# A change to a kernel

A Trainium2 kernel in raw Bass. Each change is traced through the code before it is run; then its result is given, and at the end why.

## The inputs

From the reference program:

~~~python
kernel_name = 'mk_rec_standalone_d1_rec_r8_ea7a4e'
_drawn_inputs = setup_inputs
def setup_inputs(seed: int=0):
    np.random.seed(seed)
    _w = jnp.asarray
    def _rec_inputs():
        import jax
        import jax.numpy as jnp
        _rk = jax.random.key(seed)
        r_input = -0.000520686 + 1.00062 * jax.random.normal(jax.random.fold_in(_rk, 1), (512, 64, 16), jnp.float32)
        return r_input
    r_input = _rec_inputs()
    def _L0_rec_setup():
        import jax, jax.numpy as jnp
        import numpy as np
        BATCH, FIELDS, EMBED = (256, 64, 16)
        LAYERS = [128, 128, 128]
        key = jax.random.key(seed)
        ks = jax.random.split(key, 7)
        inp = {'input': jax.random.normal(ks[0], (BATCH, FIELDS, EMBED), dtype=jnp.float32)}
        in_ch = [FIELDS * FIELDS, FIELDS * LAYERS[0], FIELDS * LAYERS[1]]
        for i, (cin, cout) in enumerate(zip(in_ch, LAYERS)):
            scale = 1.0 / np.sqrt(cin)
            inp[f'W{i}'] = jax.random.uniform(ks[1 + 2 * i], (cout, cin), jnp.float32, -scale, scale)
            inp[f'b{i}'] = jax.random.uniform(ks[2 + 2 * i], (cout,), jnp.float32, -scale, scale)
        return inp
    _L0_rec_all = _L0_rec_setup()
    _L0_rec_in = {k: v for k, v in _L0_rec_all.items() if k in ('W0', 'b0', 'W1', 'b1', 'W2', 'b2')}
    del _L0_rec_all
    return {'r_input': r_input, 'L0_rec_W0': _L0_rec_in['W0'], 'L0_rec_b0': _L0_rec_in['b0'], 'L0_rec_W1': _L0_rec_in['W1'], 'L0_rec_b1': _L0_rec_in['b1'], 'L0_rec_W2': _L0_rec_in['W2'], 'L0_rec_b2': _L0_rec_in['b2']}
def setup_inputs(seed=0):
    import zlib
    import numpy as np
    out = dict(_drawn_inputs(seed))
    spreads = {}
    factors = {}
    for name, (base, spread) in spreads.items():
        noise = np.random.default_rng([zlib.crc32(name.encode()), seed]).standard_normal(out[name].shape)
        drawn = base * np.exp(spread * noise) if base else spread * noise
        out[name] = jnp.asarray(drawn.astype(out[name].dtype))
    for name, factor in factors.items():
        out[name] = (out[name] * factor).astype(out[name].dtype)
    return out
~~~

## The kernel

This version passes the check below. Parts that the changes do not touch are left out, as marked.

~~~python
from contextlib import ExitStack
import concourse.bass as bass
from concourse import mybir
F32 = mybir.dt.float32
F32R = mybir.dt.float32r
ALU = mybir.AluOpType
ACT = mybir.ActivationFunctionType
AX = mybir.AxisListType
B, F, D = 512, 64, 16
O = 128
P = 128
L = 3
TILE_B = P // D
HALF = P // 2
HALF_B = TILE_B // 2
TILES = 4
GROUP = TILES * P
GROUP_B = TILES * TILE_B
GROUPS = B // GROUP_B
QUARTERS = 4
QG = GROUPS // QUARTERS
QB = B // QUARTERS
ZT = F // 4 + 1
ZLAST = F // 2
ZCOPIES = 3
UPPER_LOWER, LOWER_UPPER = slice(ZLAST, 2 * ZLAST), slice(2 * ZLAST, 3 * ZLAST)
ZSLOTS = 6
PARTED = tuple(range(1, 15, 2))
WHOLE = tuple(t for t in range(ZT - 1) if t not in PARTED)
PN = len(PARTED)
ZHSLOTS = 2
CF = 4
CHUNK = CF * O
CHUNKS = F // CF
YB = 4
HELPED = (1, 4, 7, 10, 13)
HN = len(HELPED)
SUMMED = tuple(c for c in range(CHUNKS) if c not in HELPED)
SCALED = (3, 9, 15)
SCALED_LAST = (3, 9, 12)
LAST_TILES = (GROUPS - 1) * TILES
HSLOTS = 3
POOL_STEPS = HN + 1
LAYER2_AT = 12
OWN_AT = 11
GRAM = HALF_B * F
QUARTER_PARTS = 8
W_PARTS = 8
QUARTER_AT = [CHUNKS + 2 + k for k in range(QUARTER_PARTS)]
LOWER_AT = 4
SUM_AT = 6
TURN_AT = LAYER2_AT + CHUNKS
LOWER_AFTER = 2
ROWS_AT = (34, 40, 46)
W2_AT = 14
PAIR_SHIFTS = 8
W1_AHEAD = 2
W1_FIRST = 6
EARLY = slice(0, P)
LATER = slice(P, GROUP)
LSLOTS = 8
W2_LOAD_AT = [k * 3 // 2 for k in range(W_PARTS)]
LATER_AT = [3 + t * 11 // ZT for t in range(ZT)]
LATER_LEFT_PARTS_AT, LATER_LEFT_LOWER_AT = LATER_AT[-1] - 2, LATER_AT[-1] - 1
LATER_UPPER_AT = LATER_AT[-1] + 1
LATER_LOWER_AT = LATER_AT[-1] + 1
LATER_PRODUCTS = (6, (0, 1, 4, 3, 3))
AHEAD_AT = [9 + t * 46 // (ZT - 1) for t in range(ZT)]
LEFT_PARTS_AT = AHEAD_AT[-1] - 5
LEFT_LOWER_AT = AHEAD_AT[-1] - 4
SPLIT_AT = AHEAD_AT[-1] + 1
AHEAD_FIRST_AT = [24 + t * 31 // (ZT - 1) for t in range(ZT)]
LATER_PARTED_AT = [{t: LATER_AT[t] - k for t in PARTED} for k in (2, 1)]
PARTED_FIRST_AT = [{AHEAD_FIRST_AT[t] - k: t for t in PARTED} for k in (6, 4)]
PARTED_AT = [{AHEAD_AT[t] - k: t for t in PARTED} for k in (6, 4)]
PRODUCTS_FIRST_AT = ((0, 0, 0, 0, 0), (2, 1, 1, 1, 2), (2, 1, 2, 1, 2), (2, 0, 0, 0, 0))
PRODUCTS_AT = ((2, 1, 1, 1, 1), (1, 1, 1, 1, 1), (1, 1, 1, 1, 1), (1, 0, 0, 0, 0))
def zslot(t):
    return t % ZSLOTS
def layer2_at(n, j):
    return LAYER2_AT + 2 if n == 0 and j == 1 else LAYER2_AT
def last_in(t, slots):
    return max(range(t % slots, ZT, slots))
def cin_kernel(nc, x, w0, b0, w1, b1, w2, b2, out):
    with ExitStack() as ctx:
        def sb(name, shape, dt=F32):
            return ctx.enter_context(nc.sbuf_tensor(name, shape, dt))
        def ps(name, shape):
            return ctx.enter_context(nc.psum_tensor(name, shape, F32))
        def sem(name):
            return ctx.enter_context(nc.semaphore(name))
        w1h = sb("w1h", [P, CHUNKS, CHUNK], F32R)
        w1l = sb("w1l", [P, CHUNKS, CHUNK], F32R)
        w2t = sb("w2t", [P, F, O])
        gram = sb("gram", [P, F, QB])
        w0t = sb("w0t", [P, len(WHOLE), O])
        w0h = sb("w0h", [P, PN, O], F32R)
        w0l = sb("w0l", [P, PN, O], F32R)
        w0left = sb("w0left", [P, O], F32R)
        z = sb("z", [P, ZSLOTS, GROUP])
        zh = sb("zh", [P, ZHSLOTS, GROUP], F32R)
        zl = sb("zl", [P, ZHSLOTS, GROUP], F32R)
        zleft = sb("zleft", [P, GROUP], F32R)
        xg = sb("xg", [P, GROUP])
        x1h = sb("x1h", [P, GROUP], F32R)
        x1l = sb("x1l", [P, GROUP], F32R)
        x0t = sb("x0t", [P, TILES, F])
        bd = sb("bd", [P, 2, GRAM + HALF_B])
        acc = sb("acc", [P, 2, CF, O])
        prod = sb("prod", [P, HSLOTS, CF, O])
        pacc = sb("pacc", [P, CF, O])
        x2 = sb("x2", [P, 2, O])
        ident = sb("ident", [P, P])
        own = sb("own", [P, TILE_B])
        own_half = sb("own_half", [P, HALF_B])
        b0c = sb("b0c", [P, 1])
        b2c = sb("b2c", [P, 1])
        b0d = sb("b0d", [P, 1])
        b2d = sb("b2d", [P, 1])
        b1r = sb("b1r", [P, O])
        sums = sb("sums", [P, L, B])
        sums0, sums1 = sums[:, 0], sums[:, 1]
        sums2_from_1 = sums[:].rearrange("p l b -> p (l b)")[:, 2 * B - QB:]
        w1raw = w2t[:].rearrange("p f o -> p (f o)")
        w2raw = gram[:].rearrange("p f b -> p (f b)")
        zfirst = [prod[:, i] for i in range(HSLOTS)] + [acc[:, 0]]
        zflat = z[:].rearrange("p t n -> p (t n)")
        zlater = [zflat[:, k * (GROUP - P):(k + 1) * (GROUP - P)] for k in range(LSLOTS)]
        xraw = zflat[0:GROUP_B, 0:2 * F * D]
        w0raw = w2raw[:, 0:F * F]
        zturned = zflat[:, ZSLOTS * GROUP - (ZT - 1) * P:]
        scratch = sums[:].rearrange("p l b -> p (l b)")
        xturned, zturned_left = scratch[:, 0:2 * F], scratch[:, 2 * F:2 * F + ZCOPIES * ZLAST]
        w0pair, w0pair_left = w2raw[:, F * O - (ZT - 1) * P:], scratch[:, 4 * F:4 * F + ZCOPIES * ZLAST]
        outs = zflat[:, 0:(B // P) * L * O].rearrange(
            "p (r n) -> p r n", r=B // P)
        y = [ps(f"y{i}", [P, CHUNK]) for i in range(YB)]
        l0 = ps("l0", [P, GROUP])
        l2p = ps("l2p", [P, 2, CHUNK])
        xt = ps("xt", [P, TILES, F])
        l2 = xt[:].rearrange("p t f -> p (t f)")[:, 0:QB]
        w0_loaded = sem("w0_loaded")
        w1_loaded = sem("w1_loaded")
        w2_loaded = sem("w2_loaded")
        bias_loaded = sem("bias_loaded")
# ... lines 146 to 176 left out
        xt_made = sem("xt_made")
        x0t_made = sem("x0t_made")
        own_made = sem("own_made")
        bd_made = sem("bd_made")
        early_turned = sem("early_turned")
        early_z_made = sem("early_z_made")
        early_left_made = sem("early_left_made")
        early_left_lowered = sem("early_left_lowered")
        early_l0_made = sem("early_l0_made")
        x1h_made = sem("x1h_made")
        x1l_made = sem("x1l_made")
        l0_used = sem("l0_used")
        y_made = sem("y_made")
        acc_step = sem("acc_step")
        prod_made = sem("prod_made")
        y_scaled = sem("y_scaled")
        pool_step = sem("pool_step")
        x2_made = sem("x2_made")
        l2p_made = sem("l2p_made")
        l2p_used = sem("l2p_used")
        l2_made = sem("l2_made")
        l2_used = sem("l2_used")
        sums_made = sem("sums_made")
        turned = sem("turned")
        outs_made = sem("outs_made")
        stored = sem("stored")
        W0_STEPS = -(-ZT // 4)
        W0_ORDER = (0, 1, 2, 4, 3)
        def w0_bank(r):
            return r % YB
        def pair_steps(r):
            return 3 * min(r + 1, W0_STEPS - 1) + (1 if r < W0_STEPS - 2 else 2) if r < W0_STEPS - 1 else 3 * (W0_STEPS - 2) + 2
        def whole_weights(r):
            return w0pair[:, 4 * r * O:4 * (r + 1) * O]
        def weights(to, r, rows, of=None):
            if r < W0_STEPS - 1:
                tiles = [t for t in PARTED if t // 4 == r]
                i, step = PARTED.index(tiles[0]), tiles[-1] - tiles[0] if len(tiles) > 1 else 1
                of = y[w0_bank(r)][:] if of is None else of
                return to[:, i:i + len(tiles), :], of.rearrange("p (t o) -> p t o", o=O)[
                    :, tiles[0] % 4:tiles[-1] % 4 + 1:step, :]
            return w0left[rows, :], y[w0_bank(r)][rows, 0:O]
        def z_rows(t):
            return P if t < ZT - 1 else ZCOPIES * ZLAST
        def in_last(tile):
            return isinstance(tile, int) and tile >= LAST_TILES
        def scaled_in(tile):
            return SCALED_LAST if in_last(tile) else SCALED
        def add_steps(scaled, upto):
            return sum(1 if c in scaled else CF for c in SUMMED if c <= upto)
        SN = add_steps(SCALED, CHUNKS)
        def added_before(tile):
            if in_last(tile):
                return SN * LAST_TILES + SN + add_steps(SCALED_LAST, CHUNKS) * (tile - LAST_TILES)
            return SN * tile + SN
        def added(tile, c):
            return added_before(tile) + add_steps(scaled_in(tile), c)
        def tile_added(tile):
            return added_before(tile + 1)
        def scaled_at(tile, c):
            before = len(SCALED) * tile
            if in_last(tile):
                before = len(SCALED) * LAST_TILES + len(SCALED_LAST) * (tile - LAST_TILES)
            return before + scaled_in(tile).index(c) + 1
        def x2_ready(tile):
            return tile + 3
        def layer2_ready(tile):
            return tile + 3
        def pool_at(tile, step):
            return POOL_STEPS * tile + (POOL_STEPS + 1 + step)
        FIRST, LAST = slice(0, TILES - 1), slice(TILES - 1, TILES)
        def columns(tiles):
            return slice(tiles.start * P, tiles.stop * P)
        def groups(engine, body):
            body(0, "first")
            for n in range(1, GROUPS - 1):
                body(n, "inner")
            body(GROUPS - 1, "last")
        block = ctx.enter_context(nc.Block())
        @block.sync
        def _(sp):
            def slot_free(n, t):
                if t in PARTED:
                    sp.wait_ge(zl_made, PN * n + PARTED.index(t) + 1)
                else:
                    sp.wait_ge(z_used, ZT * n + t + 1)
            def copies(t, to, cols, loaded):
                shift = 2 * t
                if t < ZT - 1:
                    for half in range(2):
                        sp.dma_start(to[half * F:(half + 1) * F, :],
                                     xg[shift + half:shift + half + F, cols]).then_inc(loaded, 16)
                else:
                    rows = z_rows(t)
                    sp.dma_start(to[0:rows, :], xg[shift:shift + rows, cols]).then_inc(loaded, 32)
            def first_front():
                sp.dma_start(b0c[:], b0.rearrange("(p a) -> p a", a=1)).then_inc(bias_loaded, 16)
                sp.dma_start(b2c[:], b2.rearrange("(p a) -> p a", a=1)).then_inc(bias_loaded, 16)
                sp.dma_start(b1r[:], b1.rearrange("(a o) -> a o", a=1).to_broadcast((P, O))).then_inc(bias_loaded, 16)
                sp.wait_ge(xturned_made, 1)
                for k in range(W_PARTS):
                    part = slice(k * F * O // W_PARTS, (k + 1) * F * O // W_PARTS)
                    sp.dma_start(w1raw[:, part], w1[:, part]).then_inc(w1_loaded if k < W1_FIRST else w1_rest_loaded, 16)
                sp.wait_ge(x_made, 1)
                sp.wait_ge(w1_loaded, 16 * W1_FIRST)
                for t in range(ZT):
                    if t >= LSLOTS:
                        slot_free(0, t - LSLOTS)
                    if t == 2:
                        sp.wait_ge(early_turned, W0_STEPS)
                    copies(t, zlater[t % LSLOTS], LATER, later_loaded[t % LSLOTS])
            def front(n):
                sp.wait_ge(z_made, ZT * n)
                sp.wait_ge(xt_made, n)
                for half in range(2):
                    sp.dma_start(xg[half * F:(half + 1) * F, :].rearrange("f (b d) -> f b d", d=D),
                                 x[n * GROUP_B:(n + 1) * GROUP_B].rearrange("b f d -> f b d")).then_inc(xg_loaded, 16)
                sp.wait_ge(xg_loaded, 32 * n)
                if n == 1:
                    sp.wait_ge(z_used, ZT)
                for t in range(ZT):
                    if t >= ZSLOTS:
                        slot_free(n, t - ZSLOTS)
                    elif n > 1:
                        slot_free(n - 1, last_in(t, ZSLOTS))
                    copies(t, z[:, zslot(t), :], slice(0, GROUP), b_loaded[zslot(t)])
            first_front()
            for n in range(1, GROUPS):
                front(n)
            for r in range(B // P):
                sp.wait_ge(outs_made, r + 1)
                sp.dma_start(out[r * P:(r + 1) * P, :], outs[:, r, :]).then_inc(stored, 16)
            sp.wait_ge(stored, 16 * (B // P))
        def zin(n, t):
            return zlater[t % LSLOTS] if n == 0 else z[:, zslot(t), :]
        @block.gpsimd
        def _(pool):
            pool.sem_inc(pool_step, POOL_STEPS + 1)
            pool.sem_inc(x2_made, 2)
            nc.gpsimd.memset(ident[:], 0.0)
            nc.gpsimd.memset(own[:], 1.0).then_inc(ones_set, 1)
            pool.wait_ge(ones_set, 1)
            nc.gpsimd.affine_select(out=ident[:], in_=ident[:], compare_op=ALU.not_equal, fill=1.0, base=0,
                                    pattern=[[-1, P]], channel_multiplier=1).then_inc(ident_made, 1)
            nc.gpsimd.affine_select(out=own[:], in_=own[:], compare_op=ALU.is_ge, fill=0.0, base=0,
                                    pattern=[[-D, TILE_B]], channel_multiplier=1).then_inc(ones_set, 1)
            pool.wait_ge(ones_set, 2)
            nc.gpsimd.affine_select(out=own[:], in_=own[:], compare_op=ALU.is_ge, fill=0.0, base=D - 1,
                                    pattern=[[D, TILE_B]], channel_multiplier=-1).then_inc(consts_made, 1)
            nc.gpsimd.memset(w2raw[:, F * F:(F + F // 2) * F], 0.0).then_inc(w0_spare_set, 1)
            def product(n, t):
                rows, to = z_rows(t), zin(n, t)
                cols = LATER if n == 0 else slice(0, GROUP)
                if n == 0:
                    pool.wait_ge(later_loaded[t % LSLOTS], 32 * (t // LSLOTS + 1))
                else:
                    of_group = len(range(zslot(t), ZT, ZSLOTS))
                    pool.wait_ge(b_loaded[zslot(t)], 32 * (of_group * (n - 1) + t // ZSLOTS + 1))
                nc.gpsimd.tensor_tensor(to[0:rows, :], to[0:rows, :], xg[0:rows, cols], ALU.mult).then_inc(z_made, 1)
            def add_products(tile, h):
                pool.wait_ge(prod_made, HN * tile + (HN + h + 1))
                pool.wait_ge(pool_step, pool_at(tile, h - 1))
                if h == 1:
                    pool.wait_ge(x2_made, x2_ready(tile - 1))
                    nc.gpsimd.tensor_tensor(pacc[:], prod[:, 0], prod[:, 1], ALU.add).then_inc(pool_step, 1)
                else:
                    nc.gpsimd.tensor_tensor(pacc[:], pacc[:], prod[:, h % HSLOTS], ALU.add).then_inc(pool_step, 1)
            def combine(tile, slot):
                pool.wait_ge(acc_step, tile_added(tile))
                pool.wait_ge(pool_step, pool_at(tile, HN - 1))
                nc.gpsimd.tensor_tensor(pacc[:], pacc[:], acc[:, slot], ALU.add).then_inc(pool_step, 1)
                pool.wait_ge(pool_step, pool_at(tile, HN))
                nc.gpsimd.tensor_tensor(pacc[:, 0:2], pacc[:, 0:2], pacc[:, 2:4], ALU.add).then_inc(pool_step, 1)
                pool.wait_ge(pool_step, pool_at(tile, HN + 1))
                pool.wait_ge(l2p_made, layer2_ready(tile - 2))
                nc.gpsimd.tensor_tensor(x2[:, slot], pacc[:, 0], pacc[:, 1], ALU.add).then_inc(x2_made, 1)
            def body(n, kind):
                ahead = iter(range(ZT))
                for j in range(TILES):
                    tile = n * TILES + j
                    def products(step):
                        if kind == "first" and j == 0:
                            for _ in range(LATER_PRODUCTS[1][step]):
                                product(0, next(later))
                        elif kind != "last":
                            for _ in range((PRODUCTS_FIRST_AT if kind == "first" else PRODUCTS_AT)[j][step]):
                                product(n + 1, next(ahead))
# ... lines 364 to 375 left out
        def _(act):
# ... lines 377 to 383 left out
            def part_upper(n, t):
                i = PN * n + PARTED.index(t)
                cols = LATER if n == 0 else slice(0, GROUP)
                act.wait_ge(z_made, ZT * n + t + 1)
                if i >= ZHSLOTS:
                    before = i - ZHSLOTS
                    act.wait_ge(z_used, ZT * (before // PN) + PARTED[before % PN] + 1)
                nc.scalar.copy(zh[:, i % ZHSLOTS, cols], zin(n, t)).then_inc(zh_made, 1)
            def left_parts(n):
                t = ZT - 1
                rows = slice(0, z_rows(t))
                cols = LATER if n == 0 else slice(0, GROUP)
                act.wait_ge(z_made, ZT * n + t + 1)
                if n > 0:
                    act.wait_ge(z_used, ZT * n)
                nc.scalar.copy(zleft[rows, cols], zin(n, t)[rows, :]).then_inc(left_made, 1)
            def fields(n, tiles, first):
                act.wait_ge(xt_made, n + 1)
                if not first:
                    act.wait_ge(acc_step, tile_added((n - 1) * TILES + (tiles.stop - 1)))
                    act.wait_ge(prod_made, HN * TILES * n - HN * TILES + HN * (tiles.stop + 1))
                    act.wait_ge(bd_made, TILES * n - TILES + tiles.stop)
                nc.scalar.copy(x0t[:, tiles, :], xt[:, tiles, :]).then_inc(x0t_made, 1)
            def upper(n, tiles):
                cols = columns(tiles)
                if n == 0:
                    cols = EARLY if tiles == FIRST else LATER
                    act.wait_ge(*((early_l0_made, 1) if tiles == FIRST else (z_used, ZT)))
                elif tiles == FIRST:
                    act.wait_ge(z_used, ZT * n + ZT)
                else:
                    act.wait_ge(x1l_made, 2 * n + 1)
                    act.wait_ge(y_made, CHUNKS * TILES * n)
                nc.scalar.activation(x1h[:, cols], l0[:, cols], ACT.Identity, bias=b0c[:, 0:1]).then_inc(x1h_made, 1)
            def layer2_out(tile, to):
                act.wait_ge(l2p_made, layer2_ready(tile))
                nc.scalar.copy(gram[:, :, bass.ds(to, TILE_B)].rearrange("p f (k b) -> p f k b", k=2),
                               l2p[:, :, 0:GRAM].rearrange("p k (b f) -> p f k b", f=F))
                nc.scalar.copy(sums1[:, bass.ds(tile * TILE_B, TILE_B)].rearrange("p (k b) -> p k b", k=2),
                               l2p[:, :, GRAM:GRAM + HALF_B]).then_inc(l2p_used, 1)
            def quarter_out(q):
                act.wait_ge(l2_made, q)
                nc.scalar.activation(sums2_from_1[:, bass.ds(q * QB, QB)], l2, ACT.Identity,
                                     bias=b2d[:, 0:1]).then_inc(l2_used, 1)
            def row_out(r):
                act.wait_ge(turned, r + 1)
                nc.scalar.copy(outs[:, r, :], l0[:, 0:L * O]).then_inc(outs_made, 1)
            def w2_out(c):
                act.wait_ge(w2_turned, c + 1)
                nc.scalar.copy(w2t[:, CF * c:CF * c + CF, :], l2p[:, c % 2, :].rearrange("p (f o) -> p f o", o=O)) \
                    .then_inc(w2_kept, 1)
            def w1_upper(k):
                act.wait_ge(w1_turned, k + 1)
                nc.scalar.copy(w1h[:, k, :], l2p[:, k % 2, :]).then_inc(w1h_made, 1)
            def load_w2(k):
                if k == 0:
                    act.wait_ge(w0l_made, W0_STEPS - 1)
                part = slice(k * F * O // W_PARTS, (k + 1) * F * O // W_PARTS)
                act.dma_start(w2raw[:, part], w2[:, part]).then_inc(w2_loaded, 16)
            def body(n, kind):
                act.wait_ge(x0t_made, 2 * n + 1)
                for e in range(TILES * CHUNKS):
                    j, c = divmod(e, CHUNKS)
# ... lines 447 to 455 left out
                    if e == CHUNKS * (TILES - 1):
                        act.wait_ge(x0t_made, 2 * n + 2)
                    if c in HELPED:
                        multiply(tile, j, c)
# ... lines 460 to 488 left out
            def scale(tile, j, c):
                act.wait_ge(y_made, CHUNKS * tile + c + 1)
                for k in range(CF):
                    f = CF * c + k
                    of = y[c % YB][:, k * O:(k + 1) * O]
                    last = nc.scalar.activation(of, of, ACT.Copy, scale=x0t[:, j, f:f + 1])
                last.then_inc(y_scaled, 1)
            def multiply(tile, j, c):
                h = HELPED.index(c)
                act.wait_ge(y_made, CHUNKS * tile + c + 1)
                before = h - HSLOTS if h >= HSLOTS else max(range(h, HN, HSLOTS))
                act.wait_ge(pool_step, pool_at(tile, max(before, 1) - (POOL_STEPS if h < HSLOTS else 0)))
                for k in range(CF):
                    f = CF * c + k
                    last = nc.scalar.activation(prod[:, h % HSLOTS, k, :], y[c % YB][:, k * O:(k + 1) * O],
                                                ACT.Copy, scale=x0t[:, j, f:f + 1])
                last.then_inc(prod_made, 1)
            act.wait_ge(xturned_made, 1)
            for tiles in (FIRST, LAST):
                fields(0, tiles, True)
            for i in range(W0_STEPS):
                act.wait_ge(early_turned, i + 1)
                if i < W0_STEPS - 1:
                    nc.scalar.copy(zfirst[i].rearrange("p t c -> p (t c)"), l2p[:, i % 2, :]).then_inc(early_z_made, 1)
                else:
                    rows = slice(0, z_rows(ZT - 1))
                    nc.scalar.copy(zleft[rows, EARLY], l2p[rows, i % 2, EARLY]).then_inc(early_left_made, 1)
            for k, r in enumerate(W0_ORDER):
                act.wait_ge(prep_made, k + 1)
                if r < W0_STEPS - 1:
                    nc.scalar.copy(whole_weights(r), y[w0_bank(r)][:]).then_inc(w0whole_made, 1)
                    for t in range(4 * r, 4 * r + 4):
                        if t in WHOLE:
                            nc.scalar.copy(w0t[:, WHOLE.index(t), :], y[w0_bank(r)][:, t % 4 * O:(t % 4 + 1) * O])
                part, of = weights(w0h, r, slice(0, z_rows(ZT - 1)))
                nc.scalar.copy(part, of).then_inc(wh_made, 1)
            act.wait_ge(bias_made, 1)
            upper(0, FIRST)
            for k in range(W1_AHEAD):
                w1_upper(k)
            groups(act, body)
            layer2_out(GROUPS * TILES - 1, (QG * TILES - 1) * TILE_B)
            quarter_out(QUARTERS)
            row_out(B // P - 1)
        @block.vector
        def _(dve):
            dve.sem_inc(acc_step, SN)
            def part_lower(n, t):
                i = PN * n + PARTED.index(t)
                cols = LATER if n == 0 else slice(0, GROUP)
                dve.wait_ge(zh_made, i + 1)
                nc.vector.tensor_tensor(zl[:, i % ZHSLOTS, cols], zin(n, t),
                                        zh[:, i % ZHSLOTS, cols].bitcast(F32), ALU.subtract).then_inc(zl_made, 1)
            def left_lower(n):
                dve.wait_ge(left_made, n + 1)
                cols = LATER if n == 0 else slice(0, GROUP)
                part = zleft[LOWER_UPPER, cols]
                nc.vector.tensor_tensor(part, zin(n, ZT - 1)[LOWER_UPPER, :], part.bitcast(F32),
                                        ALU.subtract).then_inc(left_lowered, 1)
            def own_rows(tile, j):
                dve.wait_ge(l2p_made, layer2_ready(tile - 2))
                dve.wait_ge(own_made, 1)
                shape = [P, HALF_B, F]
                nc.vector.tensor_tensor(bd[:, j % 2, 0:GRAM].rearrange("p (b f) -> p b f", f=F),
                                        x0t[:, j, :].unsqueeze(1).to_broadcast(shape),
                                        own_half[:].unsqueeze(2).to_broadcast(shape), ALU.mult).then_inc(bd_made, 1)
            def lower(n, tiles):
                dve.wait_ge(x1h_made, 2 * n + (1 if tiles == FIRST else 2))
                cols = columns(tiles)
                if n == 0:
                    cols = EARLY if tiles == FIRST else LATER
                nc.vector.scalar_tensor_tensor(out=x1l[:, cols], in0=l0[:, cols], scalar=b0c[:, 0:1],
                                               in1=x1h[:, cols].bitcast(F32), op0=ALU.add,
                                               op1=ALU.subtract).then_inc(x1l_made, 1)
            def sum_elements(n):
                to = sums0[:, bass.ds(n * GROUP_B, GROUP_B)]
                nc.vector.tensor_reduce(to, l0[:].rearrange("p (b d) -> p b d", d=D), AX.X,
                                        ALU.add).then_inc(l0_used, 1)
            def add_fields(tile, j, c):
                m = SUMMED.index(c)
                if m == 0:
                    dve.wait_ge(x2_made, x2_ready(tile - 2))
                if c in scaled_in(tile):
                    dve.wait_ge(y_scaled, scaled_at(tile, c))
                    dve.wait_ge(acc_step, added(tile, SUMMED[m - 1]))
                    to = acc[:, j % 2].rearrange("p k o -> p (k o)")
                    nc.vector.tensor_tensor(to, y[c % YB][:], to, ALU.add).then_inc(acc_step, 1)
                    return
                dve.wait_ge(y_made, CHUNKS * tile + c + 1)
                after_scaled = m > 0 and SUMMED[m - 1] in scaled_in(tile)
                for k in range(CF):
                    f = CF * c + k
                    to, of = acc[:, j % 2, k, :], y[c % YB][:, k * O:(k + 1) * O]
                    if after_scaled and k == 0:
                        dve.wait_ge(acc_step, added(tile, SUMMED[m - 1]))
                    elif m > 0 and not after_scaled and k % 2 == 0:
                        dve.wait_ge(acc_step, added(tile, SUMMED[m - 1]) + (k + 2 - CF))
                    if m == 0 and k > 0:
                        ins = nc.vector.tensor_scalar(to, of, x0t[:, j, f:f + 1], None, ALU.mult)
                    else:
                        ins = nc.vector.scalar_tensor_tensor(out=to, in0=of, scalar=x0t[:, j, f:f + 1],
                                                             in1=b1r[:] if m == 0 else to,
                                                             op0=ALU.mult, op1=ALU.add)
                    ins.then_inc(acc_step, 1)
            def w1_lower(k):
                dve.wait_ge(w1h_made, k + 1)
                nc.vector.tensor_tensor(w1l[:, k, :], l2p[:, k % 2, :], w1h[:, k, :].bitcast(F32),
                                        ALU.subtract).then_inc(w1l_made, 1)
            def body(n, kind):
                dve.wait_ge(x0t_made, 2 * n + 1)
                for e in range(TILES * CHUNKS):
                    j, c = divmod(e, CHUNKS)
# ... lines 601 to 606 left out
                    if e == SUM_AT and kind == "last":
                        dve.wait_ge(l0_used, GROUPS)
                        nc.vector.tensor_scalar(sums0, sums0, b0d[:, 0:1], None, ALU.add).then_inc(sums_made, 1)
                    if e == CHUNKS * (TILES - 1):
                        dve.wait_ge(x0t_made, 2 * n + 2)
                    if kind == "first" and e == LATER_LEFT_LOWER_AT:
                        left_lower(0)
# ... lines 614 to 633 left out
            for slot in range(2):
                nc.vector.tensor_tensor(bd[:, slot, GRAM:GRAM + HALF_B], own[:, 0:HALF_B], own[:, HALF_B:TILE_B], ALU.add)
            nc.vector.tensor_tensor(own_half[:], own[:, 0:HALF_B], own[:, HALF_B:TILE_B], ALU.add).then_inc(own_made, 1)
            dve.wait_ge(x_turned, 1)
            nc.vector.tensor_copy(xg[:], l0[:]).then_inc(x_made, 1)
            dve.wait_ge(xt_made, 1)
            nc.vector.tensor_copy(xturned.rearrange("p (k f) -> p k f", k=2),
                                  xt[:, 0, :].unsqueeze(1).to_broadcast([P, 2, F])).then_inc(xturned_made, 1)
            dve.wait_ge(xturned_made, 1)
            half = F // 4
            for k in range(2):
                of = xturned[:, k * half:k * half + F]
                moved = bass.AP(of.tensor, of.offset, [list(of.ap[0]), [1, half], [1, F]])
                nc.vector.tensor_tensor(
                    zturned[:, k * half * F:(k + 1) * half * F].rearrange("p (s i) -> p s i", i=F), moved,
                    xturned[:, 0:F].unsqueeze(1).to_broadcast([P, half, F]), ALU.mult).then_inc(zturned_made, 1)
            shape = [P, ZCOPIES, ZLAST]
            nc.vector.tensor_tensor(zturned_left.rearrange("p (k i) -> p k i", i=ZLAST),
                                    xturned[:, ZLAST:2 * ZLAST].unsqueeze(1).to_broadcast(shape),
                                    xturned[:, 0:ZLAST].unsqueeze(1).to_broadcast(shape),
                                    ALU.mult).then_inc(zturned_made, 1)
            dve.wait_ge(w0_loaded, 16)
            dve.wait_ge(w0_spare_set, 1)
            half, steps = F // 2, 0
            def at(of, offset, *parts):
                of = of[:, offset:offset + half]
                return bass.AP(of.tensor, of.offset, [list(of.ap[0])] + [list(p) for p in parts])
            def add_pairs(to, a, b):
                nonlocal steps
                if steps:
                    dve.wait_ge(pair_step, steps)
                nc.vector.tensor_tensor(to, a, b, ALU.add).then_inc(pair_step, 1)
                steps += 1
            for r in range(W0_STEPS - 1):
# ... lines 668 to 677 left out
                          at(w2raw, F * F - F * s0, [-F, n], [F + 1, half - 1]))
                add_pairs(at(w0pair, F * s0, [F, n], [1, half]),
                          at(w0raw, F * s0, [F, n], [F + 1, half]),
                          at(w0raw, s0, [1, n], [F + 1, half]))
                if r == 0:
                    dve.wait_ge(pair_step, steps)
                    nc.vector.tensor_copy(w0pair[:, 0:F], w0raw[:, 0:F * F:F + 1]).then_inc(pair_step, 1)
                    steps += 1
            dve.wait_ge(bias_loaded, 48)
            nc.vector.tensor_scalar(b0d[:], b0c[:], float(D), None, ALU.mult)
            nc.vector.tensor_scalar(b2d[:], b2c[:], float(D), None, ALU.mult).then_inc(bias_made, 1)
            dve.wait_ge(early_left_made, 1)
            part = zleft[LOWER_UPPER, EARLY]
            nc.vector.tensor_tensor(part, l2p[LOWER_UPPER, (W0_STEPS - 1) % 2, EARLY], part.bitcast(F32),
                                    ALU.subtract).then_inc(early_left_lowered, 1)
            dve.wait_ge(wh_made, W0_ORDER.index(W0_STEPS - 1) + 1)
            part, of = weights(w0l, W0_STEPS - 1, UPPER_LOWER)
            whole, _ = weights(w0h, W0_STEPS - 1, UPPER_LOWER)
            nc.vector.tensor_tensor(part, of, whole.bitcast(F32), ALU.subtract).then_inc(w0left_made, 1)
            for r in range(W0_STEPS - 1):
                dve.wait_ge(wh_made, W0_ORDER.index(r) + 1)
                part, of = weights(w0l, r, UPPER_LOWER, whole_weights(r))
                whole, _ = weights(w0h, r, UPPER_LOWER)
                nc.vector.tensor_tensor(part, of, whole.bitcast(F32), ALU.subtract).then_inc(w0l_made, 1)
            for k in range(W1_AHEAD):
                w1_lower(k)
            lower(0, FIRST)
            groups(dve, body)
            tile, slot = GROUPS * TILES - 1, 1
            dve.wait_ge(pool_step, pool_at(tile, HN - 1))
            dve.wait_ge(acc_step, tile_added(tile))
            nc.vector.tensor_tensor(acc[:, slot], acc[:, slot], pacc[:], ALU.add).then_inc(acc_step, 1)
            dve.wait_ge(acc_step, tile_added(tile) + 1)
            dve.wait_ge(l2p_made, layer2_ready(tile - 2))
            nc.vector.tensor_reduce(x2[:, slot], acc[:, slot].rearrange("p k o -> p o k"), AX.X,
                                    ALU.add).then_inc(x2_made, 1)
        @block.tensor
        def _(pe):
            pe.sem_inc(l2p_made, 2)
            def by_parts(to, xh, xl, wh, wl, first, last, x_stationary):
                for k, (a, b) in enumerate(((xh, wh), (xh, wl), (xl, wh))):
                    stationary, moving = (a, b) if x_stationary else (b, a)
                    ins = nc.tensor.matmul(to, stationary, moving, start=(first and k == 0), stop=(last and k == 2))
                return ins
            def layer0(n, t):
                rows = z_rows(t)
                cols = LATER if n == 0 else slice(0, GROUP)
                if t == ZT - 1:
                    pe.wait_ge(left_lowered, n + 1)
                    nc.tensor.matmul(l0[:, cols], w0left[0:rows, :], zleft[0:rows, cols], start=False,
                                     stop=True).then_inc(z_used, 1)
                    return
                if t in PARTED:
                    if n == 0:
                        pe.wait_ge(w0l_made, t // 4 + 1)
                    i = PARTED.index(t)
                    at = (PN * n + i) % ZHSLOTS
                    pe.wait_ge(zl_made, PN * n + i + 1)
                    by_parts(l0[:, cols], zh[:, at, cols], zl[:, at, cols], w0h[:, i, :], w0l[:, i, :],
                             t == 0, False, False).then_inc(z_used, 1)
                    return
# ... lines 739 to 741 left out
            def early_turn(i):
                pe.wait_ge(zturned_made, min(i // 2, 2) + 1)
                if i >= 2:
                    pe.wait_ge(early_z_made, i - 1)
                for t in range(4 * i, min(4 * i + 4, ZT)):
                    rows, at = z_rows(t), (t % 4) * P
                    of = zturned[:, t * P:(t + 1) * P] if t < ZT - 1 else zturned_left
                    last = nc.tensor.transpose(l2p[0:rows, i % 2, at:at + P], of, ident[:])
                last.then_inc(early_turned, 1)
            def turn_w0(r):
                if r >= YB:
                    pe.wait_ge(wh_made, r - YB + 1)
                pe.wait_ge(pair_step, pair_steps(r))
                for t in range(4 * r, min(4 * r + 4, ZT)):
                    of = w0pair[:, t * P:(t + 1) * P] if t < ZT - 1 else w0pair_left
                    last = nc.tensor.transpose(y[w0_bank(r)][0:z_rows(t), (t % 4) * O:(t % 4 + 1) * O], of, ident[:])
                last.then_inc(prep_made, 1)
            def turn_w1(k):
                if k == 0:
                    pe.wait_ge(w1_loaded, 16 * W1_FIRST)
                    pe.wait_ge(w1_rest_loaded, 16 * (W_PARTS - W1_FIRST))
                    pe.wait_ge(early_left_lowered, 1)
                    pe.wait_ge(early_z_made, W0_STEPS - 1)
                if k >= 2:
                    pe.wait_ge(w1l_made, k - 1)
                for i in range(CF):
                    last = nc.tensor.transpose(l2p[:, k % 2, i * O:(i + 1) * O],
                                               w1raw.rearrange("o (h f) -> o f h", f=F)[:, CF * k + i, :], ident[:])
                last.then_inc(w1_turned, 1)
            def early_layer0(r):
                pe.wait_ge(early_z_made, r + 1)
                pe.wait_ge(w0whole_made, r + 1)
                for t in range(4 * r, 4 * r + 4):
                    nc.tensor.matmul(l0[:, EARLY], whole_weights(r)[:, (t % 4) * O:(t % 4 + 1) * O],
                                     zfirst[r][:, t % 4, :], start=(t == 0), stop=False)
            def early_left():
                rows = z_rows(ZT - 1)
                pe.wait_ge(w0left_made, 1)
                pe.wait_ge(early_left_lowered, 1)
                nc.tensor.matmul(l0[:, EARLY], w0left[0:rows, :], zleft[0:rows, EARLY], start=False,
                                 stop=True).then_inc(early_l0_made, 1)
            def turn_fields():
                for j in range(TILES):
                    last = nc.tensor.transpose(xt[:, j, :], xg[0:F, j * P:(j + 1) * P], ident[0:F, 0:F])
                last.then_inc(xt_made, 1)
            def turn_row(r):
                pe.wait_ge(sums_made, 1)
                pe.wait_ge(l2_used, r + 2)
                if r > 0:
                    pe.wait_ge(outs_made, r)
                for k in range(L):
                    last = nc.tensor.transpose(l0[:, k * O:(k + 1) * O], sums[:, k, r * P:(r + 1) * P], ident[:])
                last.then_inc(turned, 1)
            def turn_w2(c):
                if c >= 2:
                    pe.wait_ge(w2_kept, c - 1)
                else:
                    pe.wait_ge(w1l_made, CHUNKS)
                for k in range(CF):
                    last = nc.tensor.transpose(l2p[:, c % 2, k * O:(k + 1) * O],
                                               w2raw.rearrange("o (h f) -> o f h", f=F)[:, CF * c + k, :], ident[:])
                last.then_inc(w2_turned, 1)
            def quarter(q, part, fields_kept):
                if part == 0:
                    pe.wait_ge(l2p_used, q * (QG * TILES) + 1)
                    pe.wait_ge(x0t_made, fields_kept)
                each = F // QUARTER_PARTS
                for f in range(part * each, (part + 1) * each):
                    last = nc.tensor.matmul(l2, w2t[:, f, :], gram[:, f, :], start=(f == 0), stop=(f == F - 1))
                if part == QUARTER_PARTS - 1:
                    last.then_inc(l2_made, 1)
            def layer2(tile, slot):
                pe.wait_ge(x2_made, x2_ready(tile))
                pe.wait_ge(bd_made, tile + 1)
                pe.wait_ge(l2p_used, tile + 1)
                for k in range(2):
                    half = slice(k * HALF, (k + 1) * HALF)
                    last = nc.tensor.matmul(l2p[:, k, 0:GRAM + HALF_B], x2[half, slot], bd[half, slot, :],
                                            start=True, stop=True)
                last.then_inc(l2p_made, 1)
            def chunk(tile, j, c):
                before, late = (c - YB) % CHUNKS, c < YB
                if before in HELPED:
                    value = HN * tile + (HN + HELPED.index(before) + 1) - (HN if late else 0)
                    pe.wait_ge(prod_made, value)
                else:
                    pe.wait_ge(acc_step, added(tile - 1 if late else tile, before))
                cols = slice(j * P, (j + 1) * P)
                by_parts(y[c % YB][:], x1h[:, cols], x1l[:, cols], w1h[:, c, :], w1l[:, c, :],
                         True, True, True).then_inc(y_made, 1)
# ... lines 832 to 853 left out
            def body(n, kind):
                for e in range(TILES * CHUNKS):
# ... lines 856 to 860 left out
                    if e == TURN_AT and kind != "last":
                        pe.wait_ge(x0t_made, 2 * n + 2)
                        pe.wait_ge(l2_used, (n // QG if kind == "inner" else 0) + 1)
                    if kind == "first" and e + W1_AHEAD < CHUNKS:
                        turn_w1(e + W1_AHEAD)
# ... lines 866 to 868 left out
                    if kind == "last" and e in ROWS_AT:
                        turn_row(ROWS_AT.index(e))
                    if kind == "first" and W2_AT <= e < W2_AT + CHUNKS:
                        if e == W2_AT:
                            pe.wait_ge(w2_loaded, 16 * W_PARTS)
                        turn_w2(e - W2_AT)
                    if c == layer2_at(n, j) and (kind != "first" or j > 0):
                        if kind == "first" and j == 1:
                            pe.wait_ge(w2_kept, CHUNKS)
                        layer2(tile - 1, (j - 1) % 2)
                    if e in QUARTER_AT and kind == "inner":
                        if n % QG == 0:
                            quarter(n // QG, QUARTER_AT.index(e), 2 * n + 2)
                    if kind == "first":
                        for t in range(ZT):
                            if e == LATER_AT[t]:
                                layer0(0, t)
                    if kind != "last":
                        at = AHEAD_FIRST_AT if kind == "first" else AHEAD_AT
                        if e == at[0]:
                            pe.wait_ge(l0_used, n + 1)
                        if e in at:
                            layer0(n + 1, at.index(e))
                        if e == TURN_AT:
                            turn_fields()
            groups(pe, body)
            layer2(GROUPS * TILES - 1, 1)
            for part in range(QUARTER_PARTS):
                quarter(QUARTERS, part, 2 * GROUPS)
            turn_row(B // P - 1)
_INS = ["r_input", "L0_rec_W0", "L0_rec_b0", "L0_rec_W1", "L0_rec_b1", "L0_rec_W2", "L0_rec_b2"]
_OUTS = [((B, L * O), "float32")]
def kernel(**inputs):
    import numpy as _np
    import concourse.bacc as _bacc
    from concourse import mybir as _mybir
    from concourse.bass_utils import run_bass_kernel_spmd as _run
    nc = _bacc.Bacc("TRN2", target_bir_lowering=False, num_devices=1)
    arrays, args = {}, []
    for name in _INS:
        a = _np.ascontiguousarray(inputs[name])
        arrays[f"in_{name}_dram"] = a
        args.append(nc.dram_tensor(f"in_{name}_dram", a.shape, _mybir.dt.from_np(a.dtype), kind="ExternalInput").ap())
    for i, (shape, dtype) in enumerate(_OUTS):
        dt = _mybir.dt.from_np(_np.dtype(dtype))
        args.append(nc.dram_tensor(f"out_{i}_dram", shape, dt, kind="ExternalOutput").ap())
    cin_kernel(nc, *args)
    r = _run(nc, [arrays], core_ids=[0])
    got = tuple(r.results[0][f"out_{i}_dram"] for i in range(len(_OUTS)))
    return got[0]
~~~

## The check

Each version is built for the chip and then run in the instruction-level simulator with its race detector on. The run must end, and the outputs must be finite and agree with the reference within bounds. A version can fail by a data race, a semaphore race, a deadlock, NaN or inf, wrong values, a read of memory that it has not written, or a refusal by the build. The simulator fills memory that was never written with NaN and refuses most reads of bytes that still belong to an earlier tile. The race detector takes semaphore waits and drains, with what follows from them, as order. Queue order serves between TensorE's matmuls and transposes, except in the row-tile case below; on another engine it does not order a compute instruction's write after an earlier compute instruction's read, whatever the distance. It also counts as data races, when nothing orders them, two engines on one PSUM bank and 32-partition quadrant, reads included; two matmuls from different row tiles of one tiling mode into one bank and quadrant; and two Pool instructions in which different Q7 cores both read or both write the same 16 partitions, the cores being counted from each operand's start partition. A wait on an engine's compute instruction covers its earlier compute instructions. Most reads of SBUF or PSUM bytes last written under another tensor's name are refused, padding included.

## Change 1, to the kernel above

~~~diff
--- before.py
+++ after.py
@@ -51,6 +51,7 @@
 SUM_AT = 6
 TURN_AT = LAYER2_AT + CHUNKS
 LOWER_AFTER = 2
+LAST_CLOCK_KEEPERS = 24
 ROWS_AT = (34, 40, 46)
 W2_AT = 14
 PAIR_SHIFTS = 8
@@ -118,6 +119,7 @@
         b0d = sb("b0d", [P, 1])
         b2d = sb("b2d", [P, 1])
         b1r = sb("b1r", [P, O])
+        b2r = sb("b2r", [P, O])
         sums = sb("sums", [P, L, B])
         sums0, sums1 = sums[:, 0], sums[:, 1]
         sums2_from_1 = sums[:].rearrange("p l b -> p (l b)")[:, 2 * B - QB:]
@@ -200,6 +202,10 @@
         turned = sem("turned")
         outs_made = sem("outs_made")
         stored = sem("stored")
+        b2r_loaded = sem("b2r_loaded")
+        b2r_made = sem("b2r_made")
+        gram_half_made = sem("gram_half_made")
+        last_rows_made = sem("last_rows_made")
         W0_STEPS = -(-ZT // 4)
         W0_ORDER = (0, 1, 2, 4, 3)
         def w0_bank(r):
@@ -303,10 +309,16 @@
             first_front()
             for n in range(1, GROUPS):
                 front(n)
-            for r in range(B // P):
+            sp.dma_start(b2r[:], b2.rearrange("(a o) -> a o", a=1).to_broadcast((P, O))).then_inc(b2r_loaded, 16)
+            for r in range(B // P - 1):
                 sp.wait_ge(outs_made, r + 1)
                 sp.dma_start(out[r * P:(r + 1) * P, :], outs[:, r, :]).then_inc(stored, 16)
-            sp.wait_ge(stored, 16 * (B // P))
+            last_rows, ahead = slice(B - P, B), slice(0, (L - 1) * O)
+            sp.wait_ge(outs_made, B // P)
+            sp.dma_start(out[last_rows, ahead], outs[:, B // P - 1, ahead]).then_inc(stored, 16)
+            sp.wait_ge(last_rows_made, 1)
+            sp.dma_start(out[last_rows, (L - 1) * O:L * O], outs[:, B // P - 1, (L - 1) * O:L * O]).then_inc(stored, 16)
+            sp.wait_ge(stored, 16 * (B // P + 1))
         def zin(n, t):
             return zlater[t % LSLOTS] if n == 0 else z[:, zslot(t), :]
         @block.gpsimd
@@ -527,9 +539,11 @@
             for k in range(W1_AHEAD):
                 w1_upper(k)
             groups(act, body)
-            layer2_out(GROUPS * TILES - 1, (QG * TILES - 1) * TILE_B)
-            quarter_out(QUARTERS)
-            row_out(B // P - 1)
+            act.wait_ge(l2p_made, layer2_ready(GROUPS * TILES - 1))
+            nc.scalar.copy(gram[:, :, QB - TILE_B:QB - HALF_B], l2p[:, 0, 0:GRAM].rearrange("p (b f) -> p f b", f=F))
+            nc.scalar.copy(sums1[:, B - TILE_B:B - HALF_B], l2p[:, 0, GRAM:GRAM + HALF_B]).then_inc(l2p_used, 1)
+            act.wait_ge(turned, B // P)
+            nc.scalar.copy(outs[:, B // P - 1, 0:(L - 1) * O], l0[:, 0:(L - 1) * O]).then_inc(outs_made, 1)
         @block.vector
         def _(dve):
             dve.sem_inc(acc_step, SN)
@@ -699,9 +713,9 @@
                 part, of = weights(w0l, r, UPPER_LOWER, whole_weights(r))
                 whole, _ = weights(w0h, r, UPPER_LOWER)
                 nc.vector.tensor_tensor(part, of, whole.bitcast(F32), ALU.subtract).then_inc(w0l_made, 1)
+            lower(0, FIRST)
             for k in range(W1_AHEAD):
                 w1_lower(k)
-            lower(0, FIRST)
             groups(dve, body)
             tile, slot = GROUPS * TILES - 1, 1
             dve.wait_ge(pool_step, pool_at(tile, HN - 1))
@@ -709,8 +723,18 @@
             nc.vector.tensor_tensor(acc[:, slot], acc[:, slot], pacc[:], ALU.add).then_inc(acc_step, 1)
             dve.wait_ge(acc_step, tile_added(tile) + 1)
             dve.wait_ge(l2p_made, layer2_ready(tile - 2))
-            nc.vector.tensor_reduce(x2[:, slot], acc[:, slot].rearrange("p k o -> p o k"), AX.X,
-                                    ALU.add).then_inc(x2_made, 1)
+            nc.vector.tensor_tensor(acc[:, slot, 0:2], acc[:, slot, 0:2], acc[:, slot, 2:4], ALU.add).then_inc(acc_step, 1)
+            dve.wait_ge(acc_step, tile_added(tile) + 2)
+            nc.vector.tensor_tensor(x2[:, slot], acc[:, slot, 0], acc[:, slot, 1], ALU.add).then_inc(x2_made, 1)
+            dve.wait_ge(b2r_loaded, 16)
+            nc.vector.tensor_scalar(b2r[:], b2r[:], float(D), None, ALU.mult).then_inc(b2r_made, 1)
+            dve.wait_ge(l2p_made, layer2_ready(tile))
+            nc.vector.tensor_copy(gram[:, :, QB - HALF_B:QB],
+                                  l2p[:, 1, 0:GRAM].rearrange("p (b f) -> p f b", f=F)).then_inc(gram_half_made, 1)
+            nc.vector.tensor_copy(sums1[:, B - HALF_B:B], l2p[:, 1, GRAM:GRAM + HALF_B]).then_inc(gram_half_made, 1)
+            dve.wait_ge(b2r_made, 1)
+            dve.wait_ge(l2_made, QUARTERS)
+            nc.vector.tensor_tensor(outs[:, B // P - 1, (L - 1) * O:L * O], l2, b2r[:], ALU.add).then_inc(last_rows_made, 1)
         @block.tensor
         def _(pe):
             pe.sem_inc(l2p_made, 2)
@@ -892,10 +916,21 @@
                         if e == TURN_AT:
                             turn_fields()
             groups(pe, body)
+            pe.wait_ge(outs_made, B // P - 1)
+            for _ in range(LAST_CLOCK_KEEPERS):
+                nc.tensor.transpose(l0[:, (L - 1) * O:L * O], ident[:], ident[:])
             layer2(GROUPS * TILES - 1, 1)
-            for part in range(QUARTER_PARTS):
-                quarter(QUARTERS, part, 2 * GROUPS)
-            turn_row(B // P - 1)
+            pe.wait_ge(x0t_made, 2 * GROUPS)
+            pe.wait_ge(l2p_used, GROUPS * TILES + 1)
+            pe.wait_ge(gram_half_made, 1)
+            for f in range(F):
+                if f == F // 2:
+                    pe.wait_ge(gram_half_made, 2)
+                    for k in range(L - 1):
+                        last = nc.tensor.transpose(l0[:, k * O:(k + 1) * O], sums[:, k, B - P:B], ident[:])
+                    last.then_inc(turned, 1)
+                last = nc.tensor.matmul(l2, gram[:, f, :], w2t[:, f, :], start=(f == 0), stop=(f == F - 1))
+            last.then_inc(l2_made, 1)
 _INS = ["r_input", "L0_rec_W0", "L0_rec_b0", "L0_rec_W1", "L0_rec_b1", "L0_rec_W2", "L0_rec_b2"]
 _OUTS = [((B, L * O), "float32")]
 def kernel(**inputs):
~~~

### Trace

1. The diff in order.
 - A constant of 24, and a new SBUF tensor `b2r` [128,128] F32.
 - Four semaphores: `b2r_loaded`, `b2r_made`, `gram_half_made`, `last_rows_made`.
 - SP: a broadcast DMA into `b2r`. The last row block of `out` is stored in two pieces, and the final wait becomes `16 * (B // P + 1)`.
 - ACT tail: copies only half k=0 of `l2p` into `gram` and `sums1`, then copies `l0[:, 0:256]` into `outs[:, 3, 0:256]`. `quarter_out(4)` is gone.
 - DVE prologue: `lower(0, FIRST)` moves ahead of two `w1_lower` calls.
 - DVE tail: the reduce becomes two adds, `b2r` is scaled, half k=1 of `l2p` is copied, and `l2 + b2r` goes to `outs`.
 - PE tail: 24 transposes into `l0[:, 256:384]`, then `layer2(63)`, then 64 matmuls with swapped operands and two transposes in their midst.

2. Space. In bytes per partition:
 - w1h, w1l, w2t, gram: 131072. w0t 4608, w0h and w0l 7168, w0left 512.
 - z 12288, zh and zl 8192, zleft, xg, x1h, x1l 8192, x0t 1024, bd 2080.
 - acc 4096, prod 6144, pacc 2048, x2 1024, ident 512, b1r 512, sums 6144, small ones 64, b2r 512.
 The sum is 196192, against about 212992 usable. PSUM is unchanged: y 4 banks, l0 1, l2p 2, xt 1.

3. Does the moved `lower(0, FIRST)` deadlock? It waits `x1h_made` 1, which ACT's `upper(0, FIRST)` gives after `early_l0_made`. ACT runs that before `w1_upper(0)`, and `w1_lower(0)` waits for `w1h_made` 1. The old first DVE instruction therefore already came after this same event, so no new cycle arises.

4. Did some PE wait on `x1l_made` 1 silently cover `w1l[:, 0]` and `w1l[:, 1]`? That cover is lost by the move. In the first body, `turn_w1(e + W1_AHEAD)` runs at e=0 with k=2 and waits `w1l_made` 1; at e=1 it waits 2; at e=7 it waits 8. These values are those of chunk e's own low part. The chunk call is among left-out lines (856-860 or 866-868). If it follows `turn_w1`, the chunk is covered; chunks 2 and later needed a `w1l_made` wait before the change too. This stays a small residue, with nothing printed against it.

5. `l0` bank around the move: DVE reads `l0[:, EARLY]` earlier than before, after ACT's upper. PE's first LATER write is at e=3 and follows chunks that read `x1l`. Finishing the read earlier can only help.

6. PE keepers: they write the l0 bank after `outs_made` 3. Rows 0 to 2 are each copied by ACT in the last body, since the old tail held only row 3; `turn_row(2)` at e=46 feeds row 2. So the count is reachable without the tail. Other l0 readers: `sum_elements(15)` precedes `sums_made`, on which `turn_row(0)` has already waited. The transposes read `ident` and write fp32 into fp32 PSUM.

7. DVE's x2: `acc_step` reaches `tile_added(63)`+1, then the in-place pair add makes +2, waited for before `x2`. The `x2` slot's earlier reader is covered by `l2p_made` at `layer2_ready(61)`. `x2_made` becomes 2+64=66, which equals `x2_ready(63)`. The sum over four k is the same apart from rounding order.

8. `l2p` after `layer2(63)`: `l2p_made` 66 is incremented on the k=1 matmul and covers k=0. ACT reads `l2p[:, 0]`, DVE reads `l2p[:, 1]`. Each is 512 fp32, one bank, so they do not collide. PE writes no `l2p` afterwards. Half k=0 goes to gram columns 120:124 and k=1 to 124:128, matching the old `(k b)` order; `sums1` gets 504:508 and 508:512.

9. Does DVE's write to `gram[:, :, 124:128]` race with ACT's older write (tile 47) or PE's quarter 3 reads? `layer2(63)` waited `l2p_used` 64, so ACT's earlier copies precede `l2p_made` 66. Quarter 3's matmuls are earlier PE instructions, covered by the same wait. Both are ordered.

10. PE's final matmuls: waits are `x0t_made` 32, `l2p_used` 65 and `gram_half_made` 1. The old `quarter(4)` waited 4*16+1=65, the same number. ACT's gram copy has no increment, but its later `sums1` copy does and covers it. `gram_half_made` 1 is DVE's gram copy, 2 its `sums1` copy, both from one in-order engine. The l2 bank was last read by `quarter_out(3)`, covered by `turn_row(2)`'s wait `l2_used` 4, and by ACT's `fields`, covered by `x0t_made`.

11. Arithmetic: `matmul(l2, gram[:, f, :], w2t[:, f, :])` gives sum over h of gram[h,b]·w2t[h,o], so [b, o], already in output layout for b = 384..511. `b2r` holds D·b2 along o on every partition, which replaces `b2d` before turning. The start flag at f=0 clears only the xt bank's bits. The two transposes at f=32 write the l0 bank and leave the open group intact, as the Trainium skill's PSUM page confines clearing to the bank written.

12. Transposes at f=32: they read `sums[:, 0:2, 384:512]`. `sums0` was covered by `sums_made`, ACT's part by `l2p_used` 65, DVE's by `gram_half_made` 2. `turned` becomes 4, which ACT awaits. ACT then reads the l0 bank while PE writes only the xt bank.

13. `outs` row 3 is zflat 1152:1536, inside slot 2 (tiles 2, 8, 14). None is in PARTED, so only DMA, Pool and PE touched the slot. ACT is ordered by `turned` 4 and DVE by `l2_made` 4, both late PE increments, and PE had waited for Pool's products to read them. The name remains `z`.

14. `b2r`: the DMA fills all partitions, DVE waits `b2r_loaded` 16, scales in place, and waits `b2r_made` 1 before reading it. The final add has one PSUM input, within the skill's VectorE limit, and fp32 output to SBUF.

15. Store: three whole rows plus two pieces make five DMAs, 80 = 16*(4+1). The first piece waits `outs_made` 4, the second `last_rows_made` 1. Columns 0:256 and 256:384 are disjoint and complete. Nothing awaits `l2_used` 5 any longer, since the removed `turn_row(3)` was its user.

16. Weighing: no certain fault appears. The riskiest new access is DVE's copy into `gram` beside ACT's, closed by separate `l2p` banks and by `gram_half_made` with `l2p_used`. The moved `lower` rests on `turn_w1`'s `w1l_made` wait. The forecast is a pass.

Verdict before the run: it passes the check (chance of passing: 88 in 100).

### Result

The version passed the check. It also gave the right result on a Trainium2 chip.

## Why change 1 passed

A near version failed with a data race:

~~~text
PsumBankConflict: PSUM bank conflict (core 0): Activation READ(l2p) and the earlier DVE READ(l2p) both use PSUM bank 6, partitions 0-31, and nothing orders them: the earlier instruction is DVE instruction #2532 and engine Activation is only synchronized with DVE instructions through #2530.
Prior Instruction I-11312 : DVE TensorCopy wait:S[l2p_made]>=66 out=[dt.float32@gram_set+124:[[8192, 128], [128, 64], [1, 4]]] in=[dt.float32@l2p_set+512:[[1024, 128], [1, 64], [64, 4]]]  update:S[gram_half_made]++1
Current Instruction I-6681 : ACT TensorCopy out=[dt.float32@sums_set+1016:[[1536, 128], [1, 8]]] in=[dt.float32@l2p_set+256:[[1024, 128], [512, 2], [1, 4]]]  update:S[l2p_used]++1
~~~

From that version to this one:

~~~diff
--- before.py
+++ after.py
@@ -542,6 +542,5 @@
             act.wait_ge(l2p_made, layer2_ready(GROUPS * TILES - 1))
             nc.scalar.copy(gram[:, :, QB - TILE_B:QB - HALF_B], l2p[:, 0, 0:GRAM].rearrange("p (b f) -> p f b", f=F))
-            nc.scalar.copy(sums1[:, B - TILE_B:B].rearrange("p (k b) -> p k b", k=2),
-                           l2p[:, :, GRAM:GRAM + HALF_B]).then_inc(l2p_used, 1)
+            nc.scalar.copy(sums1[:, B - TILE_B:B - HALF_B], l2p[:, 0, GRAM:GRAM + HALF_B]).then_inc(l2p_used, 1)
             act.wait_ge(turned, B // P)
             nc.scalar.copy(outs[:, B // P - 1, 0:(L - 1) * O], l0[:, 0:(L - 1) * O]).then_inc(outs_made, 1)
@@ -733,4 +732,5 @@
             nc.vector.tensor_copy(gram[:, :, QB - HALF_B:QB],
                                   l2p[:, 1, 0:GRAM].rearrange("p (b f) -> p f b", f=F)).then_inc(gram_half_made, 1)
+            nc.vector.tensor_copy(sums1[:, B - HALF_B:B], l2p[:, 1, GRAM:GRAM + HALF_B]).then_inc(gram_half_made, 1)
             dve.wait_ge(b2r_made, 1)
             dve.wait_ge(l2_made, QUARTERS)
@@ -926,4 +926,5 @@
             for f in range(F):
                 if f == F // 2:
+                    pe.wait_ge(gram_half_made, 2)
                     for k in range(L - 1):
                         last = nc.tensor.transpose(l0[:, k * O:(k + 1) * O], sums[:, k, B - P:B], ident[:])
~~~

The place most easily broken is the last tile's evacuation, where ACT and DVE both empty `l2p` after `l2p_made` 66 with nothing ordering one against the other. Counting the PSUM tensors in order, `y` takes banks 0 to 3, `l0` bank 4, `l2p` banks 5 and 6, and `xt` bank 7. Each half of `l2p` therefore has its own bank.

The near version let ACT copy `l2p[:, :, GRAM:GRAM + HALF_B]`, which reaches into half 1. The message names that read, I-6681, with `[512, 2]` in its input pattern, against DVE's gram copy I-11312 starting at element 512, both on bank 6. The deciding rule is in the check, in the message and in the Trainium skill's PSUM page: two engines on one bank and quadrant must be ordered, reads against reads included.

In the passing version ACT reads only `l2p[:, 0, GRAM:GRAM + HALF_B]`, and DVE reads `l2p[:, 1, GRAM:GRAM + HALF_B]`. Since DVE now writes `sums1[:, B - HALF_B:B]`, `pe.wait_ge(gram_half_made, 2)` makes the two transposes of `sums` wait for it. What happens without that wait is not run. ACT's half is covered by `l2p_used` 65. The swapped matmul gives `[b, o]` directly, so `b2r`, holding D times `b2` along the row, is the fitting bias.

The trace in hindsight. The forecast was right. Step 8 decided it: it gave each engine its own half and bank of `l2p`, which is exactly what the near version lacked. Step 10 added the two counts of `gram_half_made`, and step 12 applied them to the transposes.

Step 13 is false in "only DMA, Pool and PE touched the slot". In group 0 `zlater[3]` is also zflat 1152:1536 and serves tiles 3 and 11, both in `PARTED`, so ACT and DVE read it; DVE also wrote it through `zturned`, which starts at 1024.

Step 4 rested on the left-out place of `chunk`, and step 6 on the left-out `row_out` calls. The pass settles both doubts for the checker.

To carry over. When the evacuation of a two-bank PSUM tensor is split by bank between ACT and DVE with nothing ordering one against the other, check that every copy on each engine, the small side copies included, stays in that engine's bank, and that the consumer waits for the last copy of each engine whose bytes it reads.
